# A change to a kernel

A Trainium2 kernel in raw Bass for eight cores. Each change is traced through the code before it is run; then its result is given, and at the end why.

## The inputs

From the reference program:

~~~python
kernel_name = 'mk_seq_postln_d1_jaxref_1024_76fb9e'
def setup_inputs(seed: int = 0):
    np.random.seed(seed)
    _w = jnp.asarray
    def _L0_attn_setup():
        import jax, jax.numpy as jnp
        import numpy as np
        N_HEADS = 16
        ROPE_BASE = 10000.0
        def _rope_tables(seq_len, d_head, dtype):
            inv_freq = 1.0 / ROPE_BASE ** (jnp.arange(0, d_head, 2, dtype=jnp.float32) / d_head)
            t = jnp.arange(seq_len, dtype=jnp.float32)
            freqs = t[:, None] * inv_freq[None, :]
            return (jnp.cos(freqs).astype(dtype), jnp.sin(freqs).astype(dtype))
        def _apply_rope(x, cos, sin):
            half = x.shape[-1] // 2
            x1, x2 = (x[..., :half], x[..., half:])
            return jnp.concatenate([x1 * cos - x2 * sin, x2 * cos + x1 * sin], axis=-1)
        key = jax.random.key(seed)
        k1, k2, k3 = jax.random.split(key, 3)
        d_model = 1024
        x = jax.random.normal(k1, (2, 2048, d_model), dtype=jnp.float32)
        w_qkv = jax.random.normal(k2, (d_model, 3 * d_model), dtype=jnp.float32) * d_model ** (-0.5)
        w_out = jax.random.normal(k3, (d_model, d_model), dtype=jnp.float32) * d_model ** (-0.5)
        return {'x': x, 'w_qkv': w_qkv, 'w_out': w_out}
    _L0_attn_in = _L0_attn_setup()
    def _L0_ffn_setup():
        import jax, jax.numpy as jnp
        import numpy as np
        HIDDEN = 1024
        INNER = 4096
        def _weight_quant(w):
            scale = 1.0 / jnp.clip(jnp.mean(jnp.abs(w)), 1e-05)
            wq = jnp.clip(jnp.round(w * scale), -1.0, 1.0) / scale
            return w + jax.lax.stop_gradient(wq - w)
        def _act_quant(x):
            scale = 127.0 / jnp.clip(jnp.max(jnp.abs(x), axis=-1, keepdims=True), 1e-05)
            xq = jnp.clip(jnp.round(x * scale), -128.0, 127.0) / scale
            return x + jax.lax.stop_gradient(xq - x)
        def _bitlinear(x, w):
            return jnp.einsum('bsi,oi->bso', _act_quant(x), _weight_quant(w))
        key = jax.random.key(seed)
        k0, k1, k2, k3 = jax.random.split(key, 4)
        x = jax.random.normal(k0, (4, 2048, HIDDEN), dtype=jnp.float32)
        w_gate = jax.random.normal(k1, (INNER, HIDDEN), dtype=jnp.float32) / np.sqrt(HIDDEN)
        w_up = jax.random.normal(k2, (INNER, HIDDEN), dtype=jnp.float32) / np.sqrt(HIDDEN)
        w_down = jax.random.normal(k3, (HIDDEN, INNER), dtype=jnp.float32) / np.sqrt(INNER)
        return {'x': x, 'w_gate': w_gate, 'w_up': w_up, 'w_down': w_down}
    _L0_ffn_in = _L0_ffn_setup()
    _d = {
        "L0_attn_x": _L0_attn_in["x"],
        "L0_attn_w_qkv": _L0_attn_in["w_qkv"],
        "L0_attn_w_out": _L0_attn_in["w_out"],
        "L0_ffn_w_gate": _L0_ffn_in["w_gate"],
        "L0_ffn_w_up": _L0_ffn_in["w_up"],
        "L0_ffn_w_down": _L0_ffn_in["w_down"],
    }
    _x0 = _d["L0_attn_x"]
    _d["L0_attn_x"] = jax.random.normal(jax.random.fold_in(jax.random.key(seed), 1), (8, 2048, 1024), dtype=_x0.dtype)
    del _x0
    return _d
~~~

## The kernel

This version passes the check below. Parts that the changes do not touch are left out, as marked.

~~~python
import contextlib
import numpy as np
import ml_dtypes
import concourse.bass as bass
import concourse.mybir as mybir
from concourse.bass_utils import run_bass_kernel_spmd
F32 = mybir.dt.float32
F16 = mybir.dt.float16
BF16 = mybir.dt.bfloat16
FP8 = mybir.dt.float8e4
AF = mybir.ActivationFunctionType
ALU = mybir.AluOpType
AXX = mybir.AxisListType.X
S = 2048
D = 1024
H = 16
DH = 64
NP = 8
INNER = 4096
NT = 16
NW = INNER * D
CSTAB = 25.0
UN = 2048
INV2PI = float(np.float32(1.0 / (2.0 * np.pi)))
TPI_HI = float(np.float32(2.0 * np.pi))
TPI_LO = float(np.float32(2.0 * np.pi - np.float64(np.float32(2.0 * np.pi))))
PI_CL = float(np.nextafter(np.float32(np.pi), np.float32(0.0)))
# ... lines 28 to 30 left out
CONST_VALS = [0.0, -CSTAB, 1e-5, RND16, -RND16]
NCST = 16
SB0 = 16512
SBEND = 229368
class Lane:
    def __init__(self, sem, embed):
        self.sem = sem
        self.embed = embed
        self.n = 0
        self.q = []
        self.seen = {}
    def need(self, after):
        want = []
        for tok in after:
            if tok is None:
                continue
            sem, val = tok
            if self.seen.get(sem.name, 0) >= val:
                continue
            self.seen[sem.name] = val
            want = [w for w in want if w[0].name != sem.name] + [tok]
        return want
    def do(self, fn, *after):
        self.n += 1
        self.q.append((fn, self.need(after), self.sem, 1))
        return (self.sem, self.n)
    def quiet(self, fn, *after):
        self.q.append((fn, self.need(after), None, 0))
    def dma(self, slot, out, in_, *after):
        slot.n += 16
        self.q.append((lambda e: e.dma_start(out=out, in_=in_),
                       self.need(after), slot.sem, 16))
        return (slot.sem, slot.n)
    def turn(self, slot, out, in_, *after):
        slot.n += 16
        self.q.append((lambda e: e.dma_start_transpose(out=out, in_=in_),
                       self.need(after), slot.sem, 16))
        return (slot.sem, slot.n)
    def emit(self, eng):
        for fn, want, sem, k in self.q:
            last = None
            if self.embed and want:
                last = want[-1]
                want = want[:-1]
# ... lines 75 to 82 left out
    def __init__(self, sem):
        self.sem = sem
        self.n = 0
    def tok(self):
        return (self.sem, self.n)
def build_program():
    nc = bass.Bass("TRN2", target_bir_lowering=False)
    d_x = nc.dram_tensor("x", [S, D], F32, kind="ExternalInput").ap()
    d_xu = nc.dram_tensor("xu", [8, 128, UN], F32, kind="ExternalInput").ap()
    d_wqk = nc.dram_tensor("wqk", [8, 128, UN], F32, kind="ExternalInput").ap()
    d_wv = nc.dram_tensor("wv", [4, 128, UN], F32, kind="ExternalInput").ap()
    d_wo = nc.dram_tensor("wo", [4, 128, UN], F32, kind="ExternalInput").ap()
    d_wg = nc.dram_tensor("wg", [16, 128, UN], F32, kind="ExternalInput").ap()
    d_wu = nc.dram_tensor("wu", [16, 128, UN], F32, kind="ExternalInput").ap()
    d_wd = nc.dram_tensor("wd", [16, 128, UN], F32, kind="ExternalInput").ap()
    d_cst = nc.dram_tensor("cst", [128, NCST], F32, kind="ExternalInput").ap()
    d_pos = nc.dram_tensor("pos", [128, 512], F32, kind="ExternalInput").ap()
    d_ones = nc.dram_tensor("ones", [128, 128], F32, kind="ExternalInput").ap()
    d_out = nc.dram_tensor("out", [S, D], F32, kind="ExternalOutput").ap()
    d_tern = [nc.dram_tensor(f"tern{m}", [128, 16 * UN], FP8, kind="Internal").ap()
              for m in range(2)]
    d_aor = nc.dram_tensor("aor", [NP, 128, S], BF16, kind="Internal").ap()
    d_hq = nc.dram_tensor("hqs", [NT, 128, INNER], F16, kind="Internal").ap()
    d_y1 = nc.dram_tensor("y1s", [NT, 128, D], F32, kind="Internal").ap()
    d_tab = nc.dram_tensor("tab", [3, 32, S], BF16, kind="Internal").ap()
    es = contextlib.ExitStack()
    with es:
        def sem(name):
            return es.enter_context(nc.semaphore(name))
        pe = Lane(sem("pe"), False)
        act = Lane(sem("act"), True)
        dve = Lane(sem("dve"), True)
        pool = Lane(sem("pool"), True)
        sp = Lane(sem("sp"), False)
        def slots(name, n):
            return [Slot(sem(f"{name}{i}")) for i in range(n)]
        place = {"n": 0}
        def at(name, off, shape, dt):
            place["n"] += 1
            size = int(np.prod(shape[1:])) * mybir.dt.size(dt)
            assert SB0 + off + size <= SBEND, (off, shape)
            t = nc.alloc_sbuf_tensor_at(f"{name}_{place['n']}", [shape[0], int(np.prod(shape[1:]))],
                                        dt, offset=SB0 + off)
            v = t[:]
            if len(shape) == 3:
                v = v.rearrange("p (a b) -> p a b", a=shape[1])
            if len(shape) == 4:
                v = v.rearrange("p (a b c) -> p a b c", a=shape[1], b=shape[2])
            return v
        K = 1024
        cst = at("cst", 0, [128, NCST], F32)
        ones = at("ones", 320, [128, 128], F32)
        part = at("part", 832, [128, 3, 16], F32)
        wsc = at("wsc", 1024, [128, 16], F32)
        tiny = at("tiny", 1088, [128, 64], F32)
        dsc = at("dsc", 64, [128, NT], F32)
        st2 = at("st2", 128, [128, 40], F32)
        st = at("st", 1344, [128, 180], F32)
        onesb = at("onesb", 2080, [128, 64], BF16)
        O = 2208
        o_xT = O
        o_V = o_xT + 32 * K
        o_QK = o_V + 32 * K
        o_cs = o_QK + 24 * K
        o_E = o_cs + 8 * K
        o_LR = o_E + 10 * K
        o_ao = o_LR + 8 * K
        o_wqk = o_ao + 2 * K
        o_swp = o_wqk + 8 * K
        o_pb = o_swp + 8 * K
        o_ring = o_pb + 16 * K
        xT = at("xT", o_xT, [128, 8, S], BF16)
        V = at("V", o_V, [128, NT, H * DH], BF16)
        QK = [[at("QK", o_QK + (2 * b + w) * 4 * K, [128, S], BF16) for w in range(2)] for b in range(3)]
        cosT = at("cosT", o_cs, [128, S], BF16)
        sinT = at("sinT", o_cs + 4 * K, [128, S], BF16)
        E = [at("E", o_E + i * 2 * K, [128, 2, 512], BF16) for i in range(5)]
        Lb = [at("Lb", o_LR + i * 2 * K, [128, 512], F32) for i in range(2)]
        Rb = [at("Rb", o_LR + (2 + i) * 2 * K, [128, 512], F32) for i in range(2)]
        ao = [at("ao", o_ao + i * K, [128, 512], BF16) for i in range(2)]
        wqk = [at("wqk", o_wqk + i * 4 * K, [128, 8, 256], BF16) for i in range(2)]
        swp = [at("swp", o_swp + i * 4 * K, [128, S], BF16) for i in range(2)]
        wv = at("wv", o_pb, [128, 8, 1024], BF16)
        cmp_ = [at("cmp", o_pb + i * 4 * K, [128, UN], FP8) for i in range(2)]
        f8o = [at("f8o", o_pb + 8 * K + i * 2 * K, [128, UN], FP8) for i in range(4)]
        NR = 7
        ring = [at("ring", o_ring + i * 8 * K, [128, UN], F32) for i in range(NR)]
        tb = [at("tb", o_E + i * 2 * K, [128, 512], F32) for i in range(8)]
        tbb = [at("tbb", o_E + (16 + i) * K, [128, 512], BF16) for i in range(3)]
        TG = at("TG", o_xT, [128, 8, 4096], FP8)
        TD = at("TD", o_V, [128, 32, 1024], FP8)
        TU = at("TU", o_ring, [128, 8, 4096], FP8)
        wo = at("wo", o_wqk, [128, 8, 1024], BF16)
        h = at("h", o_QK, [128, 8, 512], F32)
        y2 = [at("y2", o_QK + 16 * K, [128, 1024], F32)]
        xqT = [at("xqT", o_cs + i * 2 * K, [128, 8, 128], BF16) for i in range(2)]
        sg = [at("sg", o_cs + 4 * K + i * K, [128, 512], BF16) for i in range(2)]
        hq = at("hq", o_E, [128, 8, 512], F16)
        hqT = at("hqT", o_LR, [128, 32, 128], BF16)
        y1 = [at("y1", o_pb + i * 4 * K, [128, 1024], F32) for i in range(2)]
        yr = [at("yr", o_pb + (2 + i) * 4 * K, [128, 1024], F32) for i in range(2)]
        o_tail = o_ring + 32 * K
        xt = [at("xt", o_tail + i * 8 * K, [128, 1024], F32) for i in range(2)]
        aot = [at("aot", o_tail + 4 * K + i * 8 * K, [128, 8, 128], BF16) for i in range(2)]
        xq = [at("xq", o_tail + 6 * K, [128, 1024], F16)]
        xraw = at("xraw", o_tail + 14 * K, [128, 8, 128], F16)
        hraw = at("hraw", o_tail + 16 * K, [128, 32, 128], F16)
        dstg = [at("dstg", o_tail + 16 * K, [128, UN], F32), at("dstg", o_LR, [128, UN], F32)]
        dcmp = [at("dcmp", o_QK + 16 * K + i * 2 * K, [128, UN], FP8) for i in range(2)]
        def banks(name, n=1):
            return es.enter_context(nc.psum_tensor(name, [128, n * 512], F32))[:]
        SC = [banks(f"sc_{i}", 2) for i in range(2)]
        AV = [banks(f"av_{i}") for i in range(2)]
        SU = banks("su")
        PJ = banks("pj")
        G = [SC[0][:, i * 512:(i + 1) * 512] for i in range(2)]
        U = [SC[1][:, i * 512:(i + 1) * 512] for i in range(2)]
        DN = AV
        OP = PJ
        def c_(i):
            return cst[:, i:i + 1]
        for i, v in enumerate(CONST_VALS):
            nc.const_aps.register(F32, v, c_(3 + i))
        s_c = slots("sc", 4)
        t_cst = sp.dma(s_c[0], cst, d_cst)
        t_pos = sp.dma(s_c[1], tb[0], d_pos)
        t_one = sp.dma(s_c[3], ones, d_ones)
        s_ring = slots("rg", NR)
        free = [None] * NR
        pend = []
        def load(src, i):
            t = sp.dma(s_ring[i], ring[i], src, free[i])
            pend.append((i, t))
        def take():
            return pend.pop(0)
        src = [d_wqk[0], d_xu[0], d_xu[1]] + [d_wv[i] for i in range(4)]
        src += [d_xu[i] for i in range(2, 8)]
        kinds = ["qk", "x", "x"] + ["v"] * 4 + ["x"] * 6
        wsrc = [d_wg, d_wu, d_wd]
        NK = 4
# ... lines 223 to 232 left out
        rest = bg[npre:]
        per = -(-len(rest) // 7)
        for c in range(7):
            if c + 2 < 8:
                k = next(k for k in range(len(rest)) if rest[k][0] != "B" or rest[k][2] < 16 - NK)
                seq += rest[:k] + [("qk", c + 2)]
                seq += rest[k:per]
# ... lines 240 to 242 left out
        def kept(u):
            return u[0] == "B" and u[2] >= 16 - NK
        def src_of(u):
            if u[0] == "qk":
                return d_wqk[u[1]]
            return wsrc[u[1]][u[2]]
# ... lines 249 to 251 left out
        def top_up(i):
            if nload["n"] < len(allsrc):
                load(allsrc[nload["n"]], i)
                nload["n"] += 1
        for i in range(NR):
            top_up(i)
        f_hi, f_lo = c_(0), c_(1)
        a1 = dve.do(lambda e: e.tensor_scalar(tb[1], tb[0], f_hi, 0.0, ALU.mult, ALU.add), t_cst, t_pos)
        a2 = dve.do(lambda e: e.scalar_tensor_tensor(tb[2], tb[0], f_lo, tb[1], ALU.mult, ALU.add), a1)
        a3 = dve.do(lambda e: e.tensor_scalar(tb[3], tb[2], INV2PI, RND32, ALU.mult, ALU.add), a2)
        a4 = dve.do(lambda e: e.tensor_scalar(tb[4], tb[3], -RND32, 0.0, ALU.add, ALU.add), a3)
        a5 = dve.do(lambda e: e.scalar_tensor_tensor(tb[5], tb[4], -TPI_HI, tb[2], ALU.mult, ALU.add), a4)
        a6 = dve.do(lambda e: e.scalar_tensor_tensor(tb[6], tb[4], -TPI_LO, tb[5], ALU.mult, ALU.add), a5)
        a7 = dve.do(lambda e: e.tensor_scalar(tb[7], tb[6], PI_CL, -PI_CL, ALU.min, ALU.max), a6)
        b1 = act.do(lambda e: e.activation(tbb[0], tb[7], AF.Sin), a7)
        b2 = act.do(lambda e: e.activation(tbb[1], tb[7], AF.Sin, scale=-1.0), a7)
        b3 = act.do(lambda e: e.activation(tb[1], tb[7], AF.Sin, scale=0.5), a7)
        a8 = dve.do(lambda e: e.tensor_tensor(tb[3], tb[1], tb[1], ALU.mult), b3)
        a9 = dve.do(lambda e: e.tensor_scalar(tbb[2], tb[3], -2.0, 1.0, ALU.mult, ALU.add), a8)
        s_t = slots("tb", 2)
        for k, tk in ((1, b2), (0, b1), (2, a9)):
            for q in range(4):
                pool.dma(s_t[0], d_tab[k][:, q * 512:(q + 1) * 512],
                         tbb[k][q * 32:(q + 1) * 32, :], tk)
        tt = s_t[0].tok()
        for b in range(4):
            pool.dma(s_t[1], cosT[b * 32:(b + 1) * 32, :], d_tab[2], tt)
            pool.dma(s_t[1], sinT[b * 32:(b + 1) * 32, :], d_tab[0 if b % 2 else 1], tt)
        t_tab = s_t[1].tok()
        t_tabw = s_t[0].tok()
        t_onb = pool.do(lambda e: e.memset(onesb, 1.0))
        alt = {"n": 0}
        def cast(dst, i, tk, *after):
            srcap = ring[i]
            if len(dst.shape) == 3:
                srcap = srcap.rearrange("p (a b) -> p a b", a=dst.shape[1])
            alt["n"] += 1
            if alt["n"] > 7 or (alt["n"] > 2 and alt["n"] % 2 == 1):
                t = dve.do(lambda e: e.tensor_copy(dst, srcap), tk, *after)
            else:
                t = act.do(lambda e: e.activation(dst, srcap, AF.Copy), tk, *after)
            free[i] = t
            top_up(i)
            return t
# ... lines 296 to 319 left out
        def proj_group(c, w, nb, bk="pj"):
            B = PJ if bk == "pj" else SU
# ... lines 322 to 349 left out
        def rope(c, w, t2):
            X, W = QK[c % 3][w], swp[w]
            def swap(bs):
                for b in bs:
                    o = b ^ 1
                    pool.dma(s_sw[w], W[b * 32:(b + 1) * 32, :], X[o * 32:(o + 1) * 32, :], t2, swp_free[w])
                if bs[0]:
                    later(11 if c else 5, lambda: finish(s_sw[w].tok()))
            def finish(ts):
                r1 = dve.do(lambda e: e.tensor_tensor(W, W, sinT, ALU.mult), ts, t_tab)
                r2 = dve.do(lambda e: e.tensor_tensor(X, X, cosT, ALU.mult))
                r3 = dve.do(lambda e: e.tensor_tensor(X, X, W, ALU.add), r1, r2)
                swp_free[w] = r3
                t_rope[(c, w)] = r3
# ... lines 364 to 367 left out
        def later(n, fn):
            todo.append((clock["n"] + n, fn))
        def tick():
            clock["n"] += 1
            due = [f for d, f in todo if d <= clock["n"]]
            todo[:] = [(d, f) for d, f in todo if d > clock["n"]]
            for f in due:
                f()
        def flush():
            while todo:
                tick()
        def pair_proj(c):
            out = []
            for w in (1, 0):
                for nb in range(4):
                    out += proj_group(c, w, nb)
            return out
        t_part = [None] * 3
        thr_due = []
        def run_thr():
            while thr_due:
                m = thr_due.pop(0)
                if t_thr[m] is None:
                    thresholds(m)
# ... lines 392 to 400 left out
        def bg_item():
# ... lines 402 to 411 left out
            if kind == "A":
                t = dve.do(lambda e: e.tensor_reduce(part[:, m, n:n + 1], ring[i], AXX, ALU.add,
                                                     apply_absolute_value=True), tk)
                t_part[m] = t
                if n >= 16 - NK and m < 2:
                    hold[(m, n)] = (i, t)
                else:
# ... lines 419 to 423 left out
            while t_thr[m] is None:
                if len(fill) % 8 == 0:
                    if m not in thr_due:
                        thr_due.append(m)
# ... lines 428 to 433 left out
            rs = wsc[:, m * 4:m * 4 + 1]
            t1 = dve.do(lambda e: e.tensor_scalar(cmp_[k], ring[i], rs, F8_STEP, ALU.mult, ALU.min, saturate=False),
                        tk, t_thr[m], cmp_free[k], t_wvdone["t"])
            t2 = dve.do(lambda e: e.tensor_scalar(f8o[k4], cmp_[k], -F8_STEP, 1.0 / F8_STEP,
                                                  ALU.max, ALU.mult, saturate=False),
                        t1, f8tok[k4])
            cmp_free[k] = t2
# ... lines 441 to 444 left out
            def store():
                sp.dma(slot, d_tern[m][:, n * UN:(n + 1) * UN], f8o[k4], t2)
                top_up(i)
            later(2, store)
        def thresholds(m):
            a = dve.do(lambda e: e.tensor_reduce(tiny[:, m:m + 1], part[:, m, :], AXX, ALU.add), t_part[m])
            t = pe.do(lambda e: e.matmul(PJ[:, 0:1], ones, tiny[:, m:m + 1], start=True, stop=True),
                      a, t_one, pj_free["pj"])
            me = wsc[:, m * 4 + 2:m * 4 + 3]
            t1 = dve.do(lambda e: e.tensor_scalar(me, PJ[:, 0:1], 1.0 / NW, 1e-5, ALU.mult, ALU.max), t)
            pj_free["pj"] = t1
            t2 = dve.do(lambda e: e.reciprocal(tiny[:, 8 + m:9 + m], me), t1)
            t_thr[m] = dve.do(lambda e: e.tensor_scalar(wsc[:, m * 4:m * 4 + 1], tiny[:, 8 + m:9 + m], F8_STEP, None,
                                                        ALU.mult), t2)
        VB = [SC[i // 2][:, (i % 2) * 512:(i % 2 + 1) * 512] for i in range(4)]
        vb_free = [None] * 4
        vn = 0
        bgacc = 0.0
        t_V = {}
        for nb in range(4):
            for pb in ((0,), (1,), (2, 3), ())[nb]:
# ... lines 466 to 468 left out
            for hf in range(2):
                for tq in range(4 * nb, 4 * nb + 4):
                    b = vn % 4
                    vn += 1
                    for kc in range(8):
# ... lines 474 to 481 left out
                        else:
                            t = pe.do(fn)
                    dst = V[:, tq, hf * 512:(hf + 1) * 512]
                    sv = VB[b]
                    vb_free[b] = act.do(lambda e, dst=dst, sv=sv: e.activation(dst, sv, AF.Copy), t)
                    t_V[(tq, hf)] = vb_free[b]
                    if nb >= 1:
                        bgacc += (npre + 1) / 24.0
                        if bgacc >= 1:
                            bgacc -= 1
                            bg_item()
                    tick()
            t_wvdone["t"] = t
        SC = [t.rearrange("p (a b) -> p a b", a=2) for t in SC]
        LAG = 3
        NE = 5
        steps = [(c, j, kc) for c in range(NP) for j in range(4) for kc in range(4 * j + 3)]
        def parts_of(s):
            c, j, kc = steps[s]
            if kc == 4 * j + 2:
                return [(kc, 256, 0), (kc + 1, 384, 256)]
            lo = max(0, kc - 4 * j) * 128
            return [(kc, lo, lo)]
        nstep = len(steps)
        t_exp = {}
        t_av = {}
        t_E = {}
        av_free = [None, None]
        su_free = pj_free["su"]
        r_free = [None, None]
        s_ao = slots("ao", 2)
        ao_last = [None, None]
        ao_tok = {}
        nfill = 0.0
        for c in range(1, NP):
            fill += pair_proj(c)
        bgdone = 0.0
        bgrate = len(seq) / float(nstep - 52)
        blk = {"n": 0}
        t_lastsc = None
        def scores(s):
            c, j, kc = steps[s]
            Q, Kt = QK[c % 3]
            out = SC[s % 2]
            toks = [t_rope[(c, 0)], t_rope[(c, 1)], t_exp.get(s - 2)]
            if s < 2:
                toks += [vb_free[2 * s], vb_free[2 * s + 1]]
            ps = parts_of(s)
            for k, lo, at_ in ps:
                for hh in range(2):
                    p0 = hh * 64
                    fn = lambda e, p0=p0, hh=hh, k=k, lo=lo, at_=at_: e.matmul(
                        out[:, hh, at_:at_ + 512 - lo], Kt[p0:p0 + 64, k * 128:(k + 1) * 128],
                        Q[p0:p0 + 64, j * 512 + lo:(j + 1) * 512], start=True, stop=True)
                    if hh == 1 and k == ps[-1][0]:
                        t = pe.do(fn)
                    else:
                        pe.quiet(fn, *toks)
                        toks = []
            Et = E[s % NE]
            more = [t_av.get(s - NE)]
            if s < NE:
                more += [t_tabw]
            a, z = ps[0][2], ps[-1][2] + 512 - ps[-1][1]
            t2 = act.do(lambda e: e.activation(Et[:, :, a:z], out[:, :, a:z], AF.Exp,
                                               bias=c_(4), scale=0.125), t, *more)
            t_exp[s] = t2
            if len(ps) == 2:
                tri = Et.rearrange("p a (b q) -> p a b q", q=256)[:, :, :, 0:128]
                t2 = pool.do(lambda e: e.affine_select(tri, tri, [[0, 2], [0, 2], [1, 128]], ALU.is_ge, 0.0,
                                                       base=0, channel_multiplier=-1), t2)
            elif kc >= 4 * j:
                tri = Et[:, :, a:a + 128]
                t2 = pool.do(lambda e: e.affine_select(tri, tri, [[0, 2], [1, 128]], ALU.is_ge, 0.0,
                                                       base=0, channel_multiplier=-1), t2)
            t_E[s] = t2
            return t
        def attend(s):
            c, j, kc = steps[s]
            n = 4 * c + j
            sp_ = kc == 4 * j + 2
            todo_ = [(0, s)] if kc == 0 else [(0, s), (1, s - 1), (1, s)] if kc == 1 else [(0, s), (1, s)]
            for what, q in todo_:
                ps = parts_of(q)
                for k, lo, at_ in ps:
                    for hh in range(2):
                        dst = (AV[n % 2], SU)[what][hh * 64:(hh + 1) * 64, lo:512]
                        w = (V[:, k, (2 * c + hh) * 64:(2 * c + hh + 1) * 64], onesb)[what]
                        end = sp_ and q == s and k == ps[-1][0]
                        fn = lambda e, hh=hh, w=w, dst=dst, q=q, k=k, lo=lo, at_=at_, end=end: e.matmul(
                            dst, w, E[q % NE][:, hh, at_:at_ + 512 - lo], start=k == 0, stop=end)
                        toks = []
                        if what == 0 and hh == 0:
                            toks = [t_E[s], t_V[(k, c // 4)], t_onb]
                            if k == 0:
                                toks += [av_free[n % 2]]
                        if what == 1 and hh == 0 and k == 0:
                            toks = [su_free]
                        if what == 1 and hh == 1 and k == ps[-1][0]:
                            t_av[q] = pe.do(fn)
                        else:
                            pe.quiet(fn, *toks)
            if sp_:
                finish_block(c, j, n, t_av[s])
        def finish_block(c, j, n, t):
            nonlocal su_free
            p = n % 2
            more = [t_tabw] if n < 2 else []
            e1 = act.do(lambda e: e.activation(Lb[p], SU, AF.Ln), t, *more)
            su_free = e1
            e2 = act.do(lambda e: e.activation(Rb[p], Lb[p], AF.Exp, scale=-1.0), e1, r_free[p])
            def norm():
                o = ao[p]
                n2 = dve.do(lambda e: e.tensor_tensor(o, AV[p], Rb[p], ALU.mult), e2, ao_last[p], *more)
                r_free[p] = n2
                av_free[p] = n2
                def store():
                    ao_tok[(c, j)] = ao_last[p] = sp.dma(s_ao[p], d_aor[c][:, j * 512:(j + 1) * 512], o, n2)
                later(2, store)
            later(4 if c < NP - 1 else 2, norm)
        s_w = slots("w2", 8)
        t_w = [[None] * 4, [None] * 4]
        def load_w(m, dst, cells, q, *after):
            n = cells // 4
            t_w[m][q] = sp.dma(s_w[4 * m + q], dst[:, n * q:n * (q + 1), :],
                                 d_tern[m][:, q * 8192:(q + 1) * 8192].rearrange(
                                     "p (a b) -> p a b", a=n), *after, *t_tern[m])
        s_in = slots("in", 4)
        s_out = slots("ot", 2)
        aot_free = [None, None]
        xt_free = [None, None]
        t_in = {}
        def load_tile(t):
            p = t % 2
            a = sp.dma(s_in[p], aot[p], d_aor.rearrange("c p s -> p c s")[:, :, t * 128:(t + 1) * 128],
                      aot_free[p], *[ao_tok[(c, t // 4)] for c in range(NP)])
            b = sp.dma(s_in[2 + p], xt[p], d_x[t * 128:(t + 1) * 128, :], xt_free[p])
            t_in[t] = (a, b)
        op_free = None
        s_xr = Slot(sem("xr"))
        s_hr = slots("hr", 4)
        xraw_free = [None]
        hraw_free = [None] * 4
        t_xraw = {}
        t_hraw = {}
        g_free = [None, None]
        u_free = [None, None]
        dn_free = [None, None]
        sg_free = [None, None]
        h_free = [None] * 8
        hq_free = [None] * 8
        xq_free = None
        xqT_free = [None, None]
        y1_free = [[], []]
        yr_free = [None, None]
        s_y1 = slots("y1", 2)
        s_yr = slots("yr", 2)
# ... lines 639 to 642 left out
        LAGD = 4
        gmean, umean, dmean = wsc[:, 2:3], wsc[:, 6:7], wsc[:, 10:11]
        def col(t, i):
            k = (t % 5) * 36 + i
            return st[:, k:k + 1]
        def cols(t, i, n):
            k = (t % 5) * 36 + i
            return st[:, k:k + n]
# ... lines 651 to 657 left out
        t_hqs = {}
        bank_free = {}
        def cols2(t, i, n):
            k = (t % 2) * 20 + i
            return st2[:, k:k + n]
# ... lines 663 to 665 left out
        def outproj(t, hf, cs=range(8)):
# ... lines 667 to 669 left out
            for c in cs:
                fn = lambda e, c=c: e.matmul(OP, aot[p][:, c, :], wo[:, c, hf * 512:(hf + 1) * 512],
                                             start=(c == 0), stop=(c == 7))
                if c == 0:
# ... lines 674 to 685 left out
            if hf == 1:
                aot_free[p] = tm
                xt_free[p] = a
                if t + 2 < NT:
                    load_tile(t + 2)
                tk1[t] = dve.do(lambda e: e.bn_aggr(cols(t, 12, 2), cols(t, 0, 12)), b)
        def norm1(t, mode):
            y = y1[t % 2]
            def rstd():
                if mode == "early":
                    a = act.do(lambda e: e.activation(col(t, 14), col(t, 13), AF.Ln, bias=c_(5)), tk1[t])
                    return act.do(lambda e: e.activation(col(t, 15), col(t, 14), AF.Exp, scale=-0.5), a)
                a = act.do(lambda e: e.activation(col(t, 14), col(t, 13), AF.Sqrt, bias=c_(5)), tk1[t])
                return dve.do(lambda e: e.reciprocal(col(t, 15), col(t, 14)), a)
            def scale(b):
                c = dve.do(lambda e: e.tensor_scalar(y, y, col(t, 12), col(t, 15), ALU.subtract, ALU.mult), b)
                t_y1s[t] = sp.dma(s_y1[t % 2], d_y1[t], y, c)
                d = dve.do(lambda e: e.tensor_reduce(col(t, 16), y, AXX, ALU.max, apply_absolute_value=True), c)
                f = dve.do(lambda e: e.tensor_scalar(col(t, 17), col(t, 16), 1e-5, 1.0 / 127.0,
                                                     ALU.max, ALU.mult), d)
                g = dve.do(lambda e: e.reciprocal(col(t, 18), col(t, 17)), f)
                dve.do(lambda e: e.tensor_tensor(col(t, 19), col(t, 17), gmean, ALU.mult))
                t_hs[t] = dve.do(lambda e: e.tensor_tensor(col(t, 20), col(t, 17), umean, ALU.mult))
                return g
            def quant(g):
                t_xq[t] = act.do(lambda e: e.activation(xq[0], y, AF.Identity, bias=c_(6), scale=col(t, 18)),
                                 g, xq_free)
                y1_free[t % 2] = [t_y1s[t], t_xq[t]]
                xturn(t)
# ... lines 715 to 725 left out
        def xturn(t):
            nonlocal xq_free
            xq_free = t_xraw[t] = sp.turn(s_xr, xraw, xq[0], t_xq[t], xraw_free[0])
        def xtrans(t):
            o = xqT[t % 2].rearrange("p a b -> p (a b)")
            t_xqT[t] = dve.do(lambda e: e.tensor_scalar(o, xraw.rearrange("p a b -> p (a b)"), -RND16, None, ALU.add),
                              t_xraw[t], xqT_free[t % 2])
            xraw_free[0] = t_xqT[t]
        def gateup(t, n):
            b = n % 2
            x_ = xqT[t % 2]
            for dst, W, wt in ((G[b], TG, t_w[0][n // 2]), (U[b], TU, t_w[1][n // 2])):
                fr = g_free[b] if dst is G[b] else u_free[b]
                for kc in range(8):
                    fn = lambda e, kc=kc, dst=dst, W=W: e.matmul(
                        dst, x_[:, kc, :], W[:, n, kc * 512:(kc + 1) * 512],
                        start=(kc == 0), stop=(kc == 7))
# ... lines 743 to 780 left out
        def hturn(t, g):
            t_hraw[g] = sp.turn(s_hr[g], hraw[:, g * 8:(g + 1) * 8, :], d_hq[t][:, g * 1024:(g + 1) * 1024],
                                t_hs_[(t, g)], hraw_free[g])
        def yload(t):
            t_yr[t] = sp.dma(s_yr[t % 2], yr[t % 2], d_y1[t], t_y1s[t], yr_free[t % 2])
        def htrans(t, g):
            o = hqT[:, g * 8:(g + 1) * 8, :].rearrange("p a b -> p (a b)")
            r = hraw[:, g * 8:(g + 1) * 8, :].rearrange("p a b -> p (a b)")
            t_hqT[g] = dve.do(lambda e: e.tensor_scalar(o, r, -RND16, None, ALU.add), t_hraw[g], t_dn.get(g))
            hraw_free[g] = t_hqT[g]
            if t + 1 < NT:
                hturn(t + 1, g)
# ... lines 793 to 817 left out
        def evac(t, banks_, tm):
            y = yr[t % 2]
            o = y2[0]
            for hf in range(2):
                sl = slice(hf * 512, (hf + 1) * 512)
                a = dve.do(lambda e, sl=sl, hf=hf: e.scalar_tensor_tensor(
                    o[:, sl], banks_[hf], dsc[:, t:t + 1], y[:, sl], ALU.mult, ALU.add),
                    tm[hf], t_yr[t], s_out[0].tok())
                bank_free[id(banks_[hf])] = a
                b = dve.do(lambda e, sl=sl, hf=hf: e.bn_stats(cols2(t, 6 * hf, 6), o[:, sl]), a)
            yr_free[t % 2] = a
            t_stat[t] = dve.do(lambda e: e.bn_aggr(cols2(t, 12, 2), cols2(t, 0, 12)), b)
        def norm2(t):
            o = y2[0]
            a = act.do(lambda e: e.activation(cols2(t, 14, 1), cols2(t, 13, 1), AF.Sqrt, bias=c_(5)), t_stat[t])
            b = dve.do(lambda e: e.reciprocal(cols2(t, 15, 1), cols2(t, 14, 1)), a)
            for hf in range(2):
                sl = slice(hf * 512, (hf + 1) * 512)
                c = dve.do(lambda e, sl=sl: e.tensor_scalar(o[:, sl], o[:, sl], cols2(t, 12, 1), cols2(t, 15, 1),
                                                            ALU.subtract, ALU.mult), b)
                sp.dma(s_out[0], d_out[t * 128:(t + 1) * 128, sl], o[:, sl], c)
        s_ds = slots("ds", 2)
        t_ds = {}
# ... lines 841 to 844 left out
        def dload(i):
            t_ds[i] = sp.dma(s_ds[i % 2], dstg[i % 2], d_wd[i], ds_free[i % 2])
        def dunit(i, step):
            k = i % 2
            if step == 0:
                rs = wsc[:, 8:9]
                t_op[i] = dve.do(lambda e: e.tensor_scalar(dcmp[k], dstg[k], rs, F8_STEP, ALU.mult, ALU.min,
                                                           saturate=False), t_ds[i], t_thr[2], dcmp_free[k])
                ds_free[k] = t_op[i]
                if i + 2 < 16:
                    dload(i + 2)
            else:
                o = TD[:, 2 * i:2 * i + 2, :].rearrange("p a b -> p (a b)")
                t_td[i] = dcmp_free[k] = dve.do(lambda e: e.tensor_scalar(o, dcmp[k], -F8_STEP, 1.0 / F8_STEP,
                                                                          ALU.max, ALU.mult, saturate=False),
                                                t_op[i], end1[0])
        stage = {"tg": 0, "tu": 0, "wo": 0, "in": 0}
        wo_in = []
        def tu(q):
            load_w(1, TU, 8, q, free[q])
        def put_wo(q):
            i, tk = wo_in[q]
            t_wo.append(dve.do(lambda e: e.tensor_copy(wo[:, 2 * q:2 * q + 2, :],
                                                       ring[i].rearrange("p (a b) -> p a b", a=2)),
                               tk, *wqk_free, *swp_free))
            free[i] = t_wo[-1]
            if i < 4:
                tu(i)
        def last_pair(s):
            nonlocal op_free, xq_free
            if not stage["tg"] and not fill:
                stage["tg"] = 1
                for q in range(4):
                    later(1 + 4 * q, lambda q=q: load_w(0, TG, 8, q, wqk_free[(NP - 1) % 2]))
            if not stage["tu"] and not seq and t_thr[2] is not None:
                stage["tu"] = 1
                wo_in.extend(take() for q in range(4))
                held = [i for i, tk in wo_in]
                for n, q in enumerate(q for q in range(4) if q not in held):
                    later(2 + 3 * n, lambda q=q: tu(q))
            if stage["tu"] and not stage["wo"] and all((NP - 1, w) in t_rope for w in range(2)):
                stage["wo"] = 1
                for q in range(4):
                    later(1 + q, lambda q=q: put_wo(q))
            if stage["wo"] and not stage["in"] and len(t_wo) == 4 and (NP - 1, 0) in ao_tok:
                stage["in"] = 1
                xt_free[:] = [free[4], free[5]]
                aot_free[:] = [free[4], free[5]]
                xq_free = free[4]
                xraw_free[0] = free[5]
# ... lines 895 to 911 left out
        for s in range(nstep + LAG):
            if s < nstep:
                c, j, kc = steps[s]
                if j == 0 and kc == 0:
                    while not all((c, w) in t_rope for w in range(2)):
                        if fill and len(fill) > 64 * (NP - 1 - c):
                            fill.pop(0)()
                        tick()
# ... lines 920 to 922 left out
                nfill += 2.7 if c == 0 else 1.78
                while fill and nfill >= 1:
                    if s == skip:
                        break
                    nfill -= 1
                    fill.pop(0)()
                    if len(fill) % 8 == 0:
                        skip = s + 1
                        break
                if len(fill) % 8 == 0:
                    run_thr()
            if s >= LAG:
                attend(s - LAG)
            tick()
            if c >= NP - 2:
                last_pair(s)
            bgdone += bgrate
            while seq and bgdone >= 1:
                bgdone -= 1
                bg_item()
        end1 = [(pe.sem, pe.n), (act.sem, act.n)]
        flush()
        assert 0 in t_xqT and 1 in t_xq
        ds_free[1] = r_free[1]
        g_free[:] = [t_exp[nstep - 2]] * 2
        u_free[:] = [t_exp[nstep - 1]] * 2
        bank_free[id(DN[0])], bank_free[id(DN[1])] = av_free
        dload(0)
        dload(1)
        for t in range(NT + LAGD):
            td = t - LAGD
            if t < NT:
                if t + 2 < NT:
                    outproj(t + 2, 0)
                if t == LAGD - 1:
                    pass
                if td >= 0:
                    yload(td)
                for n in range(8):
                    if 0 < t <= LAGD and n in (1, 2, 3):
                        hquant(t - 1, [n])
                    gateup(t, n)
                    if parts and n < 2:
                        parts.pop(0)()
                    if t < LAGD:
                        dunit(4 * t + n // 2, n % 2)
                    if n == 1 and t + 2 < NT:
                        outproj(t + 2, 1)
                    if td >= 0 and n % 2 == 0:
                        htrans(td, n // 2)
                    if n == 3 and td >= 1:
                        norm2(td - 1)
                    if n == 5 and t + 1 < NT:
                        xtrans(t + 1)
                    if n == 7 and t + 2 < NT:
                        norm1(t + 2, "apart" if t < LAGD else "whole")
                if t == LAGD - 1:
# ... lines 980 to 983 left out
                if td >= 0:
                    tm = down(td, DN)
                    if t + 1 < NT:
                        evac(td, DN, tm)
                    else:
                        held = (td, DN, tm)
            else:
                B = DN if (t - NT) % 2 else G
                if t == NT:
                    bank_free[id(G[0])], bank_free[id(G[1])] = g_free
                yload(td)
                for g in range(4):
# ... lines 996 to 1004 left out
        def _(e):
            sp.emit(e)
            for sl in s_out:
                if sl.n:
                    e.wait_ge(sl.sem, sl.n)
        @block.tensor
        def _(e):
            pe.emit(e)
        @block.scalar
        def _(e):
            act.emit(e)
        @block.vector
        def _(e):
            dve.emit(e)
        @block.gpsimd
        def _(e):
            pool.emit(e)
    return nc
def _units(w, cols):
    kk, nn = w.shape
    per = UN // cols
    a = w.reshape(kk // 128 // per, per, 128, nn // cols, cols)
    a = a.transpose(3, 0, 2, 1, 4).reshape(-1, 128, UN)
    return np.ascontiguousarray(a)
def kernel(L0_attn_x, L0_attn_w_qkv, L0_attn_w_out, L0_ffn_w_gate, L0_ffn_w_up,
           L0_ffn_w_down):
    x = np.ascontiguousarray(np.asarray(L0_attn_x, dtype=np.float32))
    wqkv = np.asarray(L0_attn_w_qkv, dtype=np.float32)
    wout = np.asarray(L0_attn_w_out, dtype=np.float32)
    wgT = np.asarray(L0_ffn_w_gate, dtype=np.float32).T
    wuT = np.asarray(L0_ffn_w_up, dtype=np.float32).T
    wdT = np.asarray(L0_ffn_w_down, dtype=np.float32).T
    q = wqkv[:, 0:1024].reshape(8, 128, 8, 128)
    k = wqkv[:, 1024:2048].reshape(8, 128, 8, 128)
    qk = np.stack([q, k], axis=3)
    wqk_u = np.ascontiguousarray(qk.transpose(2, 1, 0, 3, 4).reshape(8, 128, UN))
    wv_u = _units(wqkv[:, 2048:3072], 512)
    wo_u = _units(wout, 1024)
    wg_u = _units(wgT, 512)
    wu_u = _units(wuT, 512)
    wd_u = _units(wdT, 1024)
    if64 = 1.0 / (10000.0 ** (np.arange(0, DH, 2, dtype=np.float64) / DH))
    fr = np.tile(if64, 4)
    hi = fr.astype(np.float32)
    lo = (fr - hi.astype(np.float64)).astype(np.float32)
    cst = np.zeros((128, NCST), dtype=np.float32)
    cst[:, 0] = hi
    cst[:, 1] = lo
    for i, v in enumerate(CONST_VALS):
        cst[:, 3 + i] = v
    pos = np.repeat(np.arange(S, dtype=np.float32).reshape(4, 512), 32, axis=0)
    ones = np.ones((128, 128), dtype=np.float32)
    nc = build_program()
    in_maps = []
    for b in range(8):
        in_maps.append({
            "x": np.ascontiguousarray(x[b]), "xu": _units(x[b].T, 512),
            "wqk": wqk_u, "wv": wv_u, "wo": wo_u, "wg": wg_u, "wu": wu_u, "wd": wd_u,
            "cst": cst, "pos": np.ascontiguousarray(pos), "ones": ones,
        })
# ... lines 1065 to 1067 left out
~~~

## The check

Each version is built for the chip and then run in the instruction-level simulator with its race detector on. The run must end, and the outputs must be finite and agree with the reference within bounds. A version can fail by a data race, a semaphore race, a deadlock, NaN or inf, wrong values, a read of memory that it has not written, or a refusal by the build. The simulator fills memory that was never written with NaN and refuses most reads of bytes that still belong to an earlier tile.

## Change 1, to the kernel above

~~~diff
--- before.py
+++ after.py
@@ -138,7 +138,7 @@
         dsc = at("dsc", 64, [128, NT], F32)
         st2 = at("st2", 128, [128, 40], F32)
         st = at("st", 1344, [128, 180], F32)
-        onesb = at("onesb", 2080, [128, 64], BF16)
+        onesb = at("onesb", 2080, [128, 32], BF16)
         O = 2208
         o_xT = O
         o_V = o_xT + 32 * K
@@ -157,8 +157,8 @@
         cosT = at("cosT", o_cs, [128, S], BF16)
         sinT = at("sinT", o_cs + 4 * K, [128, S], BF16)
         E = [at("E", o_E + i * 2 * K, [128, 2, 512], BF16) for i in range(5)]
-        Lb = [at("Lb", o_LR + i * 2 * K, [128, 512], F32) for i in range(2)]
-        Rb = [at("Rb", o_LR + (2 + i) * 2 * K, [128, 512], F32) for i in range(2)]
+        Lb = [at("Lb", o_LR + i * K, [128, 256], F32) for i in range(2)]
+        Rb = [at("Rb", o_LR + (2 + i) * K, [128, 256], F32) for i in range(2)]
         ao = [at("ao", o_ao + i * K, [128, 512], BF16) for i in range(2)]
         wqk = [at("wqk", o_wqk + i * 4 * K, [128, 8, 256], BF16) for i in range(2)]
         swp = [at("swp", o_swp + i * 4 * K, [128, S], BF16) for i in range(2)]
@@ -192,12 +192,13 @@
         def banks(name, n=1):
             return es.enter_context(nc.psum_tensor(name, [128, n * 512], F32))[:]
         SC = [banks(f"sc_{i}", 2) for i in range(2)]
-        AV = [banks(f"av_{i}") for i in range(2)]
+        av2 = banks("av", 2)
+        AV = av2.rearrange("p (d b q) -> p d b q", d=2, b=2)
         SU = banks("su")
         PJ = banks("pj")
         G = [SC[0][:, i * 512:(i + 1) * 512] for i in range(2)]
         U = [SC[1][:, i * 512:(i + 1) * 512] for i in range(2)]
-        DN = AV
+        DN = [av2[:, i * 512:(i + 1) * 512] for i in range(2)]
         OP = PJ
         def c_(i):
             return cst[:, i:i + 1]
@@ -564,20 +565,36 @@
             for what, q in todo_:
                 ps = parts_of(q)
                 for k, lo, at_ in ps:
-                    for hh in range(2):
-                        dst = (AV[n % 2], SU)[what][hh * 64:(hh + 1) * 64, lo:512]
-                        w = (V[:, k, (2 * c + hh) * 64:(2 * c + hh + 1) * 64], onesb)[what]
-                        end = sp_ and q == s and k == ps[-1][0]
-                        fn = lambda e, hh=hh, w=w, dst=dst, q=q, k=k, lo=lo, at_=at_, end=end: e.matmul(
-                            dst, w, E[q % NE][:, hh, at_:at_ + 512 - lo], start=k == 0, stop=end)
+                    strips = []
+                    for d in (range(2) if what == 0 else (0,)):
+                        for par in range(2):
+                            bs = [b for b in (par, par + 2) if b * 128 >= lo]
+                            strips += [(d, par, hh, bs) for hh in range(2) if bs]
+                    for i, (d, par, hh, bs) in enumerate(strips):
+                        r = 32 * (2 * par + hh)
+                        O = AV[r:r + 32, d, n % 2, :] if what == 0 else SU[r:r + 32, 0:256]
+                        src_ = E[q % NE][:, hh, :]
+                        if len(bs) == 2:
+                            O = O.rearrange("p (b i) -> p b i", b=2)
+                            src_ = src_.rearrange("p (b o i) -> p b o i", b=2, o=2)[:, :, par, :]
+                            assert at_ == lo
+                        else:
+                            O = O[:, 128 * (bs[0] // 2):128 * (bs[0] // 2) + 128]
+                            a = bs[0] * 128 - lo + at_
+                            src_ = src_[:, a:a + 128]
+                        v = (2 * c + hh) * 64 + d * 32
+                        w = (V[:, k, v:v + 32], onesb)[what]
+                        end = k == 4 * j + 2 + par
+                        fn = lambda e, w=w, O=O, src_=src_, k=k, end=end: e.matmul(
+                            O, w, src_, start=k == 0, stop=end)
                         toks = []
-                        if what == 0 and hh == 0:
+                        if what == 0 and i == 0:
                             toks = [t_E[s], t_V[(k, c // 4)], t_onb]
                             if k == 0:
                                 toks += [av_free[n % 2]]
-                        if what == 1 and hh == 0 and k == 0:
+                        if what == 1 and i == 0 and k == 0:
                             toks = [su_free]
-                        if what == 1 and hh == 1 and k == ps[-1][0]:
+                        if what == 1 and i == len(strips) - 1 and k == ps[-1][0]:
                             t_av[q] = pe.do(fn)
                         else:
                             pe.quiet(fn, *toks)
@@ -587,12 +604,15 @@
             nonlocal su_free
             p = n % 2
             more = [t_tabw] if n < 2 else []
-            e1 = act.do(lambda e: e.activation(Lb[p], SU, AF.Ln), t, *more)
+            e1 = act.do(lambda e: e.activation(Lb[p], SU[:, 0:256], AF.Ln), t, *more)
             su_free = e1
             e2 = act.do(lambda e: e.activation(Rb[p], Lb[p], AF.Exp, scale=-1.0), e1, r_free[p])
             def norm():
                 o = ao[p]
-                n2 = dve.do(lambda e: e.tensor_tensor(o, AV[p], Rb[p], ALU.mult), e2, ao_last[p], *more)
+                two = lambda ap: ap.rearrange("p (d q) -> p d q", d=2)
+                n2 = dve.do(lambda e: e.tensor_tensor(two(o), AV[:, :, p, :],
+                                                      Rb[p].unsqueeze(1).broadcast_to([128, 2, 256]),
+                                                      ALU.mult), e2, ao_last[p], *more)
                 r_free[p] = n2
                 av_free[p] = n2
                 def store():
@@ -613,8 +633,11 @@
         t_in = {}
         def load_tile(t):
             p = t % 2
-            a = sp.dma(s_in[p], aot[p], d_aor.rearrange("c p s -> p c s")[:, :, t * 128:(t + 1) * 128],
-                      aot_free[p], *[ao_tok[(c, t // 4)] for c in range(NP)])
+            r, q0 = 64 * (t % 2), t // 4 * 512 + t % 4 // 2 * 128
+            for d in range(2):
+                a = sp.dma(s_in[p], aot[p][64 * d:64 * d + 64], d_aor.rearrange("c p s -> p c s")[
+                    r:r + 64, :, q0 + 256 * d:q0 + 256 * d + 128],
+                           aot_free[p], *[ao_tok[(c, t // 4)] for c in range(NP)])
             b = sp.dma(s_in[2 + p], xt[p], d_x[t * 128:(t + 1) * 128, :], xt_free[p])
             t_in[t] = (a, b)
         op_free = None
@@ -946,7 +969,7 @@
         ds_free[1] = r_free[1]
         g_free[:] = [t_exp[nstep - 2]] * 2
         u_free[:] = [t_exp[nstep - 1]] * 2
-        bank_free[id(DN[0])], bank_free[id(DN[1])] = av_free
+        bank_free[id(DN[0])] = bank_free[id(DN[1])] = av_free[(NP * 4 - 1) % 2]
         dload(0)
         dload(1)
         for t in range(NT + LAGD):
@@ -1039,7 +1062,7 @@
     qk = np.stack([q, k], axis=3)
     wqk_u = np.ascontiguousarray(qk.transpose(2, 1, 0, 3, 4).reshape(8, 128, UN))
     wv_u = _units(wqkv[:, 2048:3072], 512)
-    wo_u = _units(wout, 1024)
+    wo_u = _units(wout.reshape(8, 2, 2, 32, 1024).transpose(0, 2, 1, 3, 4).reshape(1024, 1024), 1024)
     wg_u = _units(wgT, 512)
     wu_u = _units(wuT, 512)
     wd_u = _units(wdT, 1024)
~~~

### Trace

**Step 1. The hunks, in order.**
- `onesb` shrinks to [128, 32] BF16.
- `Lb`, `Rb` become [128, 256] F32, at `o_LR` + 0, 1K, 2K, 3K.
- `av2` is one two-bank PSUM tensor; `AV` views it as (d, b, q) = (2, 2, 256); `DN` is its two banks.
- `attend`: the matmuls become 32-partition strips at `r = 32 * (2 * par + hh)`, into `AV[r:r + 32, d, n % 2, :]` or `SU[r:r + 32, 0:256]`; `end` and the wait conditions change.
- `finish_block`: `Ln` reads `SU[:, 0:256]`; `norm` reads `AV[:, :, p, :]` and a broadcast `Rb[p]`.
- `load_tile`: two 64-partition DMAs on `s_in[p]`.
- `bank_free` of both `DN` banks becomes `av_free[1]`.
- Host: rows of `wout` are permuted.

**Step 2. Space and operand legality.** PSUM holds 2 + 2 (`SC`) + 2 (`av2`) + 1 + 1 = 8 banks, as before. SBUF tensors only shrink. Each strip has a [128, 32] stationary operand, at most 256 moving columns, and an output inside one bank starting at partition 0, 32, 64 or 96. The Trainium skill, "TensorE: Matmul & The Clock Gate", lists those four starts as the tile positions, taken from the output's first partition. `norm` has one PSUM input and one SBUF input; the `d` step of 512 elements stays inside the 1024-element row of `av2`. `onesb` is set by `memset(onesb, 1.0)` and waited for through `t_onb`. The printed lines give no ground for a refusal.

**Step 3. Strip indices, block n = 0 (c = 0, j = 0, steps 0 to 2).**
- kc = 0: lo = 0; par 0 takes blocks [0, 2], par 1 takes [1, 3]; `at_ == lo` holds.
- kc = 1: lo = 128; par 0 takes [2], output columns 128:256, a = 256; par 1 takes [1, 3], `at_` = 128 = lo.
- kc = 2, part (2, 256, 0): par 0 takes [2] with a = 0; par 1 takes [3] with a = 128. Part (3, 384, 256): par 1 takes [3] with a = 256.

The `Exp` of step 2 writes `Et` columns 0:384, so all three reads are written bytes. For j = 3, kc = 0 to 12 have lo = 0, and kc = 13, 14 repeat the pattern. `end` fires at k = 4j + 2 for par 0 and k = 4j + 3 for par 1, the last write of each. The indices are sound.

**Step 4. Does one `start` clear another open group?** At k = 0 the eight AV strips are (d, par, hh): bank d, quadrant 2·par + hh, eight distinct bank × quadrant pairs, each writing all 256 columns. The four SU strips take four quadrants. Block n + 1 starts in the same banks only after the last matmul of block n in the matmul stream, so it clears bits of a finished group and leaves its data. Accumulation survives.

**Step 5. Which banks do blocks n and n + 1 use?** `"p (d b q) -> p d b q"` puts element offset d·512 + b·256 + q. A bank is 512 fp32, so `d` picks the bank and `b = n % 2` picks a half inside it. Block 0 owns columns 0:256 of both banks, block 1 columns 256:512 of both banks, each on all four quadrants. Before the change the parity picked the bank.

**Step 6. Is `norm` of block 0 ordered against the matmuls of block 1?**
- `attend(2)` is recorded at s = 5 and calls `finish_block(0, 0, 0, t_av[2])`, with `later(4, norm)`. The ticks at s = 5, 6, 7, 8 bring `norm` due at the tick of s = 8.
- Block 1 is steps 3 to 9, recorded at s = 6 to 12. Every one writes `AV[r:r + 32, d, 1, :]` over both banks.
- Waits of those matmuls: `t_E[s]`, `t_V`, `t_onb`, and at k = 0 `av_free[n % 2]` = `av_free[1]`, which is `None` here. The SU strips wait on `su_free` = `e1`, which precedes `norm`.
- Waits of `n2`: `e2`, `ao_last[0]` (`None`), `t_tabw`. `e2` leads back to `e1`, `t_av[2]` and `t_tabw`.

Could a chain through other instructions close it? Take `attend(5)`, recorded at s = 8 just before the `tick()` that records `n2`. Its waits were fixed before `n2` had a token, and any VectorE token it or earlier matmuls wait on is lower than that of `n2`, so it does not follow `n2`. In the other direction, `n2` would need a wait, its own or an earlier VectorE one, that leads back, directly or through other engines, to a `pe` count at or past `t_av[5]`. The printed users of `t_av` are the `Exp` of step s + 5 and `finish_block`, both recorded later. The waits of `proj_group` and `bg_item` are left out; the projection matmuls of `fill` at s = 8 are recorded before `attend(5)`, so their tokens are lower. Neither direction is ordered.

The Trainium skill, "PSUM — Partial Sum Buffer", states that a TensorE write and a VectorE read on one bank × quadrant collide even at disjoint columns, and that guards go by bank, not address. `n2` reads both banks on all 128 partitions while block 1 writes them: a bank conflict.

**Step 7. Middle and last trips.** Block n = 13 waits at k = 0 on `av_free[1]`, the `norm` of block 11, not of block 12; `norm` of block 12 is again recorded four ticks into block 13. For c = 7 the delay is 2 ticks and the overlap remains. Only `norm` of block 31 has no successor in `attend`.

**Step 8. `Lb`, `Rb`.** They now lie over `tb[5]` and `tb[6]` (`o_LR` = `o_E` + 10K). `e1` waits on `t_tabw` for n < 2 and `e2` on `e1`; `t_tabw` follows the table stores that follow `a7`, `b1`, `b2`, `a9`. `Rb[p]` reuse waits on `r_free[p]`. Shapes agree at 256 columns, and every SU quadrant is written at k = 0.

**Step 9. Layout through `d_aor`.** `ao` partition is 64·par + 32·hh + i, column 256·d + 128·(b // 2) + token. Tile t = 6: j = 1, block 2, r = 0, q0 = 512 + 128 = 640; d = 1 reads columns 896:1024. Tile t = 15: r = 64, q0 = 1664, d = 1 ends at 2048, in bounds. `aot` partition becomes 64·d + 32·hh + i. The host reshape (c, hh, d, 32) transposed to (c, d, hh, 32) gives `wo` that same row order, so the values would match.

**Step 10. `s_in[p]` with two DMAs.** The slot rises by 32 per tile and `a` keeps the second token, 32 then 64. The full count needs both transfers, and the next pair waits on `aot_free[p]`. The line of `outproj` that consumes `t_in` is left out.

**Step 11. `DN`.** (8·4 − 1) % 2 = 1; `av_free[1]` is `norm` of block 31, a higher `dve` count than that of block 30, so it covers both reads. `DN` is a fixed list, so the `id` keys hold. The wait in `down` is left out.

**Step 12. Weighing.** Indices, flags, layout and semaphores close. One fault stands: `norm` reading `AV[:, :, p, :]` is unordered with the next block's matmuls into the other half of the same banks and quadrants, first at blocks 0 and 1 and then at every block but the last. The bytes are disjoint, so a detector working by address alone would let the run pass with right values. The check names bank conflicts, and the missing order is structural. The forecast is a data race by PSUM bank conflict.

Verdict before the run: it fails with a data race (chance of passing: 17 in 100).

### Result

The version failed with a data race.

~~~text
PsumBankConflict: PSUM bank conflict (core 0): DVE READ(av) and the earlier PE WRITE(av) both use PSUM bank 4, partitions 0-31, and nothing orders them: the earlier instruction is PE instruction #471 and engine DVE is only synchronized with PE instructions through #408.
Prior Instruction I-1547 :  PE Matmult out=[dt.float32@av_set+256:[[1024, 32], [1, 256]]] in=[dt.bfloat16@E_21_63_set:[[1024, 128], [256, 2], [1, 128]], dt.bfloat16@V_11_53_set+3072:[[16384, 128], [1, 32]]] start_tensor_calc=False stop_tensor_calc=False tile_size=(128, 32) tile_position=(0, 0) 
Current Instruction I-11676 : DVE TensorTensor wait:S[tb0]>=192 out=[dt.bfloat16@ao_29_71_set:[[512, 128], [1, 512]]] in=[dt.float32@av_set:[[1024, 128], [512, 2], [1, 256]], dt.float32@Rb_27_69_set:[[256, 128], [0, 2], [1, 256]]] op=AluOpType.mult  update:S[dve]++1
~~~

## Trying a fix

Step 6 found it: `av_set+256` with k = 3 (`V_11_53_set+3072`), `E[1]`, is block 1's step 6, PE #471; the DVE read is block 0's `norm`, ordered only through #408. The repair lets parity pick the bank again and `d` its half, with one `start` per quadrant.

~~~diff
--- before.py
+++ after.py
@@ -194,5 +194,5 @@
         SC = [banks(f"sc_{i}", 2) for i in range(2)]
         av2 = banks("av", 2)
-        AV = av2.rearrange("p (d b q) -> p d b q", d=2, b=2)
+        AV = av2.rearrange("p (b d q) -> p b d q", b=2, d=2)
         SU = banks("su")
         PJ = banks("pj")
@@ -573,5 +573,5 @@
                     for i, (d, par, hh, bs) in enumerate(strips):
                         r = 32 * (2 * par + hh)
-                        O = AV[r:r + 32, d, n % 2, :] if what == 0 else SU[r:r + 32, 0:256]
+                        O = AV[r:r + 32, n % 2, d, :] if what == 0 else SU[r:r + 32, 0:256]
                         src_ = E[q % NE][:, hh, :]
                         if len(bs) == 2:
@@ -585,7 +585,8 @@
                         v = (2 * c + hh) * 64 + d * 32
                         w = (V[:, k, v:v + 32], onesb)[what]
-                        end = k == 4 * j + 2 + par
-                        fn = lambda e, w=w, O=O, src_=src_, k=k, end=end: e.matmul(
-                            O, w, src_, start=k == 0, stop=end)
+                        first = k == 0 and d == 0
+                        end = k == 4 * j + 2 + par and d == 1 - what
+                        fn = lambda e, w=w, O=O, src_=src_, first=first, end=end: e.matmul(
+                            O, w, src_, start=first, stop=end)
                         toks = []
                         if what == 0 and i == 0:
@@ -611,5 +612,5 @@
                 o = ao[p]
                 two = lambda ap: ap.rearrange("p (d q) -> p d q", d=2)
-                n2 = dve.do(lambda e: e.tensor_tensor(two(o), AV[:, :, p, :],
+                n2 = dve.do(lambda e: e.tensor_tensor(two(o), AV[:, p, :, :],
                                                       Rb[p].unsqueeze(1).broadcast_to([128, 2, 256]),
                                                       ALU.mult), e2, ao_last[p], *more)
~~~

Adjacent blocks now use different banks, and `av_free[n % 2]` guards reuse. Both `d` halves share a bank and quadrant, so a second `start` would clear the first half's bits. With `start` only at d = 0, the d = 1 strip finds its bits clear and overwrites all 256 columns. `SU` keeps its flags. The remaining risks are the left-out lines of `outproj` and the simulator's handling of that first write without `start`. Chance of passing: 84 in 100.

The patched version passed the check.

The run confirms in the simulator, with the version not run on a chip, that the patch cures the fault: parity picks the bank, and one `start` covers both `d` halves. The change's strips stay, and only the halves' separate banks and accumulation groups go. The left-out `outproj` lines stay unread. `bank_free[id(DN[0])] = bank_free[id(DN[1])]` could return to per-parity tokens, since the token given to `DN[0]` now names block 31 without need.

## Why change 1 failed

The rule comes from the Trainium skill, "PSUM — Partial Sum Buffer": two engines on one bank × quadrant collide even at disjoint columns. On a chip an overlap would raise `PSUM_COLLISION` and could corrupt the read (not run).

In the original kernel each parity owned a bank, so `norm` read one bank while the next block filled the other, and `av_free` guarded the return to the first.

The trace in hindsight. Steps 5 and 6 decided it, by the true cause, and step 12 named the right pair of blocks. Step 6 tested `attend(5)`; the message names a matmul of `attend(6)`, which lies in the range of steps 3 to 9 that it listed.

One count is off. Step 7 says "four ticks into block 13"; the first of the four ticks precedes that block's first `attend`, so `norm` is recorded three steps in.

Step 12 also says "The check names bank conflicts"; the check as printed names a data race and says nothing of banks, so that support was not there. The first result settles step 12's doubt: the detector checks banks, not only addresses. It also shows that no left-out wait in `proj_group` or `bg_item` ordered this pair.

Steps 10 and 11 rested on left-out lines of `outproj` and `down`. The failing run did not settle them; the patched version passed with the hunks of steps 9 to 11 unchanged, which bears them out together but tests none alone.

To carry over. When a change re-views a double-buffered PSUM tensor, compute which index selects the bank (512 fp32 elements) and which the 32-partition quadrant. If the buffer parity selects neither, a per-parity free token lets the reader of one block collide with the matmuls of the next, unless another wait orders them.
